# A change to a kernel

A Trainium2 kernel in raw Bass. Each change is traced through the code before it is run; then its result is given, and at the end why.

## The inputs

From the reference program:

~~~python
kernel_name = 'mk_xattn_seq_d2_seqx_r4_78c51e'
~~~

The reference program's inputs, by name, type and shape:

~~~text
x: float32 [8, 256, 256]
ctx_1024: float32 [8, 77, 256]
mask_Bx1x1xS2_if1: int32 [8, 1, 1, 77]
mask_BxSxS2_ik1: int32 [8, 256, 77]
L0_xattn_wv: float32 [16, 16]
L0_xattn_wk: float32 [16, 16]
L0_xattn_wq: float32 [16, 16]
L0_xattn_w_out: float32 [256, 256]
L0_xattn_b_out: float32 [256]
L0_xattn_g1: float32 [256]
L0_xattn_beta1: float32 [256]
L0_xattn_w_ff1: float32 [256, 1024]
L0_xattn_b_ff1: float32 [1024]
L0_xattn_w_ff2: float32 [1024, 256]
L0_xattn_b_ff2: float32 [256]
L0_xattn_g2: float32 [256]
L0_xattn_beta2: float32 [256]
L1_xattn_W_Q: float32 [256, 256]
L1_xattn_W_K: float32 [256, 256]
L1_xattn_W_V: float32 [256, 256]
L1_xattn_W_O: float32 [256, 256]
L1_xattn_gamma: float32 [256]
L1_xattn_beta: float32 [256]
~~~

## The kernel

This version passes the check below. Parts that the changes do not touch are left out, as marked.

~~~python
from contextlib import ExitStack
import concourse.bass as bass
from concourse import mybir
F32 = mybir.dt.float32
F32R = mybir.dt.float32r
BF16 = mybir.dt.bfloat16
I32 = mybir.dt.int32
ALU = mybir.AluOpType
ACT = mybir.ActivationFunctionType
AX_X = mybir.AxisListType.X
P = 128
B = 8
S = 256
KEYS = 77
E = 256
FF = 1024
HEADS = 16
HD = E // HEADS
QT = S // P
EC = E // P
FC = FF // P
HH = HEADS // EC
UNITS = QT * EC
BANKS = 2
BH = HH // BANKS
# ... lines 26 to 31 stand in the diff
EPS = 1e-5
SCALE = (1.0 / float(E) ** 0.5, 1.0 / float(HD) ** 0.5)
def nth(batch, per, k=0):
    return batch * per + (k + 1)
def build(nc, d, out):
    ctx = ExitStack()
    with ctx:
        def sb(name, shape, dt=F32):
            return ctx.enter_context(nc.sbuf_tensor(name, shape, dt))
        def pb(name, shape, dt=F32):
            return ctx.enter_context(nc.psum_tensor(name, shape, dt))
        def sem(name):
            return ctx.enter_context(nc.semaphore(name))
        def pair(name):
            return [sem(f"{name}_l0"), sem(f"{name}_l1")]
# ... lines 47 to 52 stand in the diff
        g1c, beta1c, g2c, beta2c = (cols[:, EC * n:EC * n + EC] for n in range(4))
        b_ff1c = cols[:, 4 * EC:]
        shift_cols = sb("shift_cols", [P, FC + EC])
        h_shift, q_shift = shift_cols[:, 0:FC], shift_cols[:, FC:]
        b_out_r, g1_r, beta1_r, b_ff2_r, g2_r, beta2_r, gamma_r, beta_r = (rows[:, n, :] for n in range(8))
        beta1_ff2_r = sb("beta1_ff2_r", [P, E])
        wk_rep = sb("wk_rep", [HD, P])
# ... lines 60 to 66 stand in the diff
        w2 = sb("w2", [P, FC, E])
        w1_s = sb("w1_s", [P, 2, EC, FF], F32R)
        w2_s = sb("w2_s", [P, 2, FC, E], F32R)
        wq1 = sb("wq1", [P, EC, E])
        wq1_s = sb("wq1_s", [P, 2, EC, E], F32R)
        wk1 = sb("wk1", [P, EC, E])
        wv1 = sb("wv1", [P, EC, E])
        wo1 = sb("wo1", [P, EC, E])
# ... lines 75 to 88 stand in the diff
        diff = sb("diff", [P, HH, KEYS])
        prob = sb("prob", [P, TCOLS])
        prob_t = sb("prob_t", [P, TCOLS])
        rden = sb("rden", [P, 2 * PAIRS, 2])
        att = [sb(f"att{n}", [P, QT, E]) for n in range(2)]
        att_s = [sb(f"att_s{n}", [P, 2, EC, S], F32R) for n in range(2)]
# ... lines 95 to 98 left out
        rstd = [sb(f"rstd{n}", [P, QT]) for n in range(3)]
        xhat = [sb(f"xhat{n}", [P, QT, E]) for n in range(3)]
        xn_s = [sb(f"xn_s{n}", [P, 2, EC, S], F32R) for n in range(2)]
        x1_res = sb("x1_res", [P, QT, E])
# ... lines 103 to 109 stand in the diff
        p_v = pb("p_v", [P, 512])
        ring = [pb(f"ring{n}", [P, 512]) for n in range(3)]
        pt_flat = p_t[:, :, :].rearrange("p a b -> p (a b)")[:, 0:TCOLS]
        pv_all = p_v[:, 0:2 * PAIRS * PW].rearrange("p (j c) -> p j c", c=PW)
        ld_const = sem("ld_const")
        ld_fold = sem("ld_fold")
# ... lines 116 to 122 left out
        ld_xt = sem("ld_xt")
# ... lines 124 to 133 left out
        g_ready = sem("g_ready")
# ... lines 135 to 148 left out
        k_bd_first = sem("k_bd_first")
        beta1_ff2_ready = sem("beta1_ff2_ready")
        k_mm = pair("k_mm")
        k_a_ready = pair("k_a_ready")
        k_b_ready = pair("k_b_ready")
        x_a_ready = sem("x_a_ready")
        x_b_ready = sem("x_b_ready")
# ... lines 156 to 159 left out
        scores_mm = pair("scores_mm")
# ... lines 161 to 188 left out
        q_a_ready = sem("q_a_ready")
        q_b_ready = sem("q_b_ready")
        o_ready = sem("o_ready")
        block = ctx.enter_context(nc.Block())
        def iterations(eng, body, last_tail):
            body(0, 0, None, None)
            body(1, 1, 0, None)
            with eng.Fori(2, B - 1) as i:
                body(i, i, i - 1, i - 2)
            body(B - 1, B - 1, B - 2, B - 3)
            body(B, None, B - 1, B - 2)
            last_tail(B - 1)
        def more(b):
            return b is not None and not (isinstance(b, int) and b + 1 >= B)
# ... lines 203 to 205 left out
        def _(sp):
            def of_batch(a, b):
                return a[bass.ds(b * P, P)] if not isinstance(b, int) else a[b * P:b * P + P]
            def load_ctx_t(layer, b):
                sp.dma_start(ctx_t[layer][:], of_batch(d["ctx_t"], b)).then_inc(ld_ctx_t[layer], 16)
            def load_mask(layer, b):
                sp.dma_start(m_i[layer][:], of_batch(d["mask0" if layer == 0 else "mask1"], b)).then_inc(ld_mask[layer], 16)
# ... lines 213 to 218 stand in the diff
            sp.dma_start(ctx_ab[:], of_batch(d["ctx_ab"], 0)).then_inc(ld_ctx_ab, 16)
            sp.dma_start(wv_rep[:], d["wv_rep"]).then_inc(ld_wout, 16)
            sp.dma_start(w_out[:], d["w_out"]).then_inc(ld_wout, 16)
            sp.dma_start(cols[:], d["cols"]).then_inc(ld_rows, 16)
            sp.dma_start(w1[:], d["w1"]).then_inc(ld_w1, 16)
            sp.dma_start(rows[:], d["rows"]).then_inc(ld_rows, 16)
            sp.dma_start(x_n[:], of_batch(d["x_n"], 0)).then_inc(ld_xn, 16)
            sp.dma_start(w2[:], d["w2"]).then_inc(ld_w2, 16)
            sp.dma_start(wq1[:], d["wq1"]).then_inc(ld_qo1w, 16)
            sp.dma_start(wo1[:], d["wo1"]).then_inc(ld_qo1w, 16)
            sp.dma_start(wk1[:], d["wk1"]).then_inc(ld_kv1w, 16)
# ... lines 230 to 236 stand in the diff
                    sp.wait_ge(bias_ready[0], nth(b, 1))
                    load_mask(0, b + 1)
                    sp.wait_ge(v_bd_ready[0], nth(b, 1))
                    sp.dma_start(ctx_ab[:], of_batch(d["ctx_ab"], b + 1)).then_inc(ld_ctx_ab, 16)
                if b is not None:
                    if p is not None:
                        sp.wait_ge(k_mm[1], nth(p, 1))
                        sp.wait_ge(v1_mm, nth(p, 2, 1))
                    load_ctx_t(1, b)
                    if p is not None:
                        sp.wait_ge(bias_ready[1], nth(p, 1))
                    load_mask(1, b)
                if t is not None:
                    sp.wait_ge(o_ready, nth(t, 2, 1))
                    sp.dma_start(of_batch(out, t), o_n[:]).then_inc(stored, 16)
                if more(b):
                    sp.wait_ge(y_ready[0], nth(b, 1))
                    sp.dma_start(x_n[:], of_batch(d["x_n"], b + 1)).then_inc(ld_xn, 16)
            def last_tail(b):
                for qt in range(QT):
                    sp.wait_ge(o_ready, nth(b, 2, qt))
                    sp.dma_start(out[b * P:b * P + P, qt], o_n[:, qt]).then_inc(stored, 16)
            iterations(sp, body, last_tail)
            sp.wait_ge(stored, 16 * (B - 1 + QT))
        @block.tensor
        def _(pe):
            q_of = [x_s, q_s]
            def products(o, lhs, rhs, start, stop):
                for n, (l, r) in enumerate(((0, 0), (0, 1), (1, 0))):
                    last = pe.matmul(o, lhs(l), rhs(r), start=start and n == 0, stop=stop and n == 2)
                return last
            def scores(layer, b, u, before):
# ... lines 269 to 278 stand in the diff
                    pe.wait_ge(k_bd_ready[layer], nth(b, 2 * EC, 2 * half + 1))
                for n in range(BANKS):
                    if before is not None:
                        pe.wait_ge(diff_ready[before[0]], nth(before[1], UNITS * BANKS, before[2] * BANKS + n))
# ... lines 283 to 291 stand in the diff
                    pe.wait_ge(prob_t_ready[before[0]], nth(before[1], UNITS, before[2]))
                for j in range(PAIRS):
                    pe.transpose(p_t[:, 0, j * P:(j + 1) * P], prob[:, j * P:(j + 1) * P], ident[:])
                pe.transpose(p_t[:, 1, 0:P], prob[:, PAIRS * P:], ident[:]).then_inc(turned_mm[layer], 1)
            def values(layer, b, u, before):
                half = u % EC
# ... lines 298 to 300 left out
                if half == 0 and before is not None:
                    pe.wait_ge(att_ready[before[0]], nth(before[1], QT, before[2] // EC))
                for j in range(PAIRS):
                    pe.matmul(pv_all[:, half * PAIRS + j, :], prob_t[:, j * P:(j + 1) * P],
                              v_bd[layer][:, 0, half * PAIRS + j, :], start=(half == 0 and j == 0), stop=False,
                              skip_group_check=True)
                pe.matmul(pv_all[:, half * PAIRS:(half + 1) * PAIRS, :], prob_t[:, PAIRS * P:],
                          v_bd[layer][:, 1, half * PAIRS:(half + 1) * PAIRS, :], start=False, stop=True,
                          skip_group_check=True).then_inc(pv_mm[layer], 1)
            def keys(layer, b, bank):
# ... lines 311 to 322 stand in the diff
                for c in range(EC):
                    last = pe.matmul(bank[:, part * E:(part + 1) * E], ctx_t[1][:, c, part * P:(part + 1) * P], wv1[:, c, :],
                                     start=(c == 0), stop=(c == EC - 1))
                last.then_inc(v1_mm, 1)
            def turn_rows(src, bank):
                for c in range(EC):
                    for qt in range(QT):
                        last = pe.transpose(bank[:, c * S + qt * P:c * S + (qt + 1) * P],
                                            src[:, qt, c * P:(c + 1) * P], ident[:])
                return last
            def to_rows(lhs, w, chunks, bank, qt):
                for c in range(chunks):
                    last = products(bank[:, qt * E:(qt + 1) * E], lambda l: lhs[:, l, c, qt * P:(qt + 1) * P],
                                    lambda r: w[:, r, c, :], c == 0, c == chunks - 1)
                return last
            def to_columns(w, m, rhs, o):
                for c in range(EC):
                    last = products(o, lambda l: w[:, l, c, m * P:(m + 1) * P], lambda r: rhs[:, r, c, :],
                                    c == 0, c == EC - 1)
                return last
            def attention_out(layer, b, bank):
                pe.wait_ge(att_ready[layer], nth(b, QT, QT - 1))
                turn_rows(att[layer], bank).then_inc(att_t_mm[layer], 1)
            def project(layer, b, bank):
                pe.wait_ge(att_b_ready[layer], nth(b, 1))
                for qt in range(QT):
                    last = to_rows(att_s[layer], (w_vout_s, wo1_s)[layer], EC, bank, qt)
                last.then_inc(proj_mm[layer], 1)
            def normed_to_columns(n, b, bank):
                pe.wait_ge(xhat_ready[n], nth(b, QT, QT - 1))
                turn_rows(xhat[n], bank).then_inc(x_t_mm[n], 1)
            def ff1(b, g, bank):
                if g == 0:
                    pe.wait_ge(xn_b_ready[0], nth(b, 1))
                for f in (2 * g, 2 * g + 1):
                    last = to_columns(w1_s, f, xn_s[0], bank[:, (f % 2) * S:(f % 2 + 1) * S])
                last.then_inc(h_mm, 1)
            def query_1(b, bank):
                pe.wait_ge(xn_b_ready[1], nth(b, 1))
                for m in range(EC):
                    last = to_columns(wq1_s, m, xn_s[1], bank[:, m * S:(m + 1) * S])
                last.then_inc(q_mm, 1)
            def fold_shift(w, beta, chunks, bank):
                for m in chunks:
                    for c in range(EC):
# ... lines 368 to 374 stand in the diff
            pe.wait_ge(ident_b_ready, 1)
            pe.wait_ge(ld_const, 16)
            def body(i, b, p, t):
# ... lines 378 to 392 left out
                if p is None and t is None:
# ... lines 394 to 396 left out
                    for c in range(EC):
                        last = pe.matmul(ring[1][:, c * E:(c + 1) * E], wv_bd[:], w_out[:, c, :], start=True, stop=True)
                    last.then_inc(wvout_mm, 1)
# ... lines 400 to 412 left out
                else:
                    s_(0)
                    t_(0)
                    if p is not None:
                        pe.wait_ge(k_b_ready[1], nth(p, 1))
# ... lines 418 to 453 left out
                if more(b):
                    if t is not None:
                        pe.wait_ge(att_b_ready[1], nth(t, 1))
                    elif p is not None:
                        pe.wait_ge(shift_ready, 2)
                    keys(0, b + 1, ring[2])
                v_(4)
                s_(4)
                if b is None:
                    project(1, t, ring[0])
                    s_(5)
                    t_(5)
                    s_(6)
                    v_(5)
                    t_(6)
# ... lines 469 to 472 left out
                else:
# ... lines 474 to 478 left out
                        attention_out(0, b, ring[1])
                    if not later(b):
                        fold_shift(w1, beta1c, range(3, 5), ring[0])
                    if t is not None:
                        if not later(t):
                            pe.wait_ge(wo1_b_ready, 1)
                        project(1, t, ring[0])
                    s_(5)
                    t_(5)
                    if b is not None:
                        if more(b):
                            pe.wait_ge(k_b_ready[0], nth(b + 1, 1))
# ... lines 491 to 513 left out
            def last_tail(b):
                def turn_tile(qt, bank):
                    pe.wait_ge(att_ready[1], nth(b, QT, qt))
                    for c in range(EC):
                        last = pe.transpose(bank[:, c * P:(c + 1) * P], att[1][:, qt, c * P:(c + 1) * P], ident[:])
                    last.then_inc(att_t_mm[1], 1)
                def project_tile(qt, bank):
                    pe.wait_ge(att_b_ready[1], nth(b, 1, qt))
                    to_rows(att_s[1], wo1_s, EC, bank, qt).then_inc(proj_mm[1], 1)
# ... lines 523 to 530 left out
        @block.vector
        def _(dve):
            def bias_of(layer, b):
                dve.wait_ge(ld_mask[layer], 16 * b + 16)
# ... lines 535 to 541 stand in the diff
            def split(dst, src, done, count):
                dve.tensor_copy(dst[0], src).then_inc(done, 1)
                dve.wait_ge(done, count)
                dve.tensor_tensor(dst[1], src, dst[0].bitcast(F32), ALU.subtract).then_inc(done, 1)
            def low_scaled_weight(split, w, g, c, a_ready, done):
                dve.wait_ge(a_ready, c + 1)
# ... lines 548 to 567 stand in the diff
            dve.tensor_tensor(wv_bd[:].rearrange("p (h c) -> p h c", h=HH), wv_rep[:].rearrange("p (h c) -> p h c", h=HH),
                              by_head, ALU.mult).then_inc(wv_bd_ready, 1)
            dve.wait_ge(ld_v_mask, 16)
            for layer in range(2):
                dve.tensor_copy(v_bd[layer][:, :, :, 2 * HD:], v_mask[:, :, :, 2 * HD:]).then_inc(ones_ready, 1)
            dve.wait_ge(ones_ready, 2)
            def shifted(layer, b, u, before):
                four = p_s[:, :, 0:BH * KEYS].rearrange("p n (h k) -> p n h k", h=BH)
                for n in range(BANKS):
                    dve.wait_ge(scores_mm[layer], nth(b, UNITS * BANKS, u * BANKS + n))
                    dve.tensor_reduce(neg_max[:, n * BH:(n + 1) * BH], four[:, n], AX_X, ALU.max, negate=True)\
# ... lines 579 to 581 left out
                for n in range(BANKS):
                    dve.wait_ge(max_ready[layer], nth(b, UNITS * BANKS, u * BANKS + n))
                    dve.tensor_tensor(diff[:, n * BH:(n + 1) * BH], four[:, n],
                                      neg_max[:, n * BH:(n + 1) * BH].unsqueeze(2).to_broadcast((P, BH, KEYS)), ALU.add)\
                       .then_inc(diff_ready[layer], 1)
            def normalise(layer, b, qt):
                dve.wait_ge(pv_mm[layer], nth(b, UNITS, qt * EC + EC - 1))
                dve.reciprocal(rden[:], pv_all[:, :, 2 * HD:]).then_inc(rden_ready[layer], 1)
                dve.wait_ge(rden_ready[layer], nth(b, QT, qt))
                dve.tensor_tensor(att[layer][:, qt, :].rearrange("p (j h c) -> p j h c", h=2, c=HD),
                                  pv_all[:, :, 0:2 * HD].rearrange("p j (h c) -> p j h c", h=2),
                                  rden[:].unsqueeze(3).to_broadcast((P, 2 * PAIRS, 2, HD)), ALU.mult)\
                   .then_inc(att_ready[layer], 1)
            def residual_sum(n, b, bank, res):
                dve.tensor_tensor(ysum[n][:].rearrange("p q e -> p (q e)"), bank[:], res[:].rearrange("p q e -> p (q e)"),
                                  ALU.add).then_inc(y_ready[n], 1)
# ... lines 598 to 604 left out
            def sum_and_stats_1(b, qt):
                dve.wait_ge(ff2_mm, nth(b, QT, qt))
                dve.tensor_tensor(ysum[1][:, qt, :], ring[qt][:, qt * E:(qt + 1) * E], x1_res[:, qt, :], ALU.add)\
# ... lines 608 to 612 left out
            def normed(n, b):
                dve.wait_ge(rstd_ready[n], nth(b, 2, 1))
                for qt in range(QT):
                    dve.tensor_scalar(xhat[n][:, qt, :], ysum[n][:, qt, :], mean_var[n][:, qt, 0:1],
                                      rstd[n][:, qt:qt + 1], ALU.subtract, ALU.mult).then_inc(xhat_ready[n], 1)
            def split_hidden(b, g):
                dve.wait_ge(h_ready, nth(b, FC, 2 * g + 1))
# ... lines 620 to 630 stand in the diff
                seq = [(1, t, UNITS - 1) if t is not None else (0, p, UNITS - 1) if p is not None else None] + unit
                def d_(s):
                    if unit[s] is not None:
                        shifted(*unit[s], seq[s])
# ... lines 635 to 643 left out
                if not later(b):
                    low_part(w_vout_s, ring[1][:], wvout_a_ready, 1, wvout_b_ready)
                if t is not None:
                    normalise(1, t, 1)
                if p is not None:
                    if later(p):
                        dve.wait_ge(scores_mm[1], nth(p - 1, UNITS * BANKS, UNITS * BANKS - 1))
# ... lines 651 to 657 left out
                if t is not None:
                    low_part(att_s[1], ring[2][:], att_a_ready[1], nth(t, 1), att_b_ready[1])
                if p is not None:
# ... lines 661 to 663 left out
                    if t is None:
                        dve.wait_ge(shift_mm, 5)
                        dve.tensor_copy(q_shift, ring[2][:, 0:EC]).then_inc(shift_ready, 1)
# ... lines 667 to 673 left out
                if p is not None:
                    low_part(xn_s[1], ring[0][:], xn_a_ready[1], nth(p, 1), xn_b_ready[1])
                if p is not None:
                    low_query(p, ring[0])
                    dve.wait_ge(v1_mm, nth(p, 2, 1))
# ... lines 679 to 685 stand in the diff
                    normalise(0, b, 1)
                d_(4)
# ... lines 688 to 693 stand in the diff
                    residual_sum(0, b, ring[2], x_n)
                    statistics(0, b)
                if t is not None:
                    dve.wait_ge(proj_mm[1], nth(t, 1))
                    dve.wait_ge(x2_res_ready, nth(t, 2, 1))
                    residual_sum(2, t, ring[0], x2_res)
                if not later(b):
# ... lines 701 to 706 stand in the diff
                    for c in range(EC):
                        low_scaled_weight(wq1_s, wq1, g2c, c, wq1_a_ready, wq1_b_ready)
                if p is not None and b is not None:
                    normalise(1, p, 0)
                if t is not None:
                    statistics(2, t)
                if b is not None:
                    low_part(xn_s[0], ring[0][:], xn_a_ready[0], nth(b, 1), xn_b_ready[0])
                d_(7)
                if p is not None and b is None:
                    normalise(1, p, 0)
                if t is not None:
                    if later(t):
# ... lines 720 to 726 stand in the diff
                    tile = slice(qt * P, (qt + 1) * P)
                    dve.tensor_tensor(att_s[1][:, 1, :, tile], bank[:, 0:EC * P].rearrange("p (c q) -> p c q", c=EC),
                                      att_s[1][:, 0, :, tile].bitcast(F32), ALU.subtract).then_inc(att_b_ready[1], 1)
                def sum_tile(qt, bank):
                    dve.wait_ge(proj_mm[1], nth(b, 1, qt))
                    dve.tensor_tensor(ysum[2][:, qt, :], bank[:, qt * E:(qt + 1) * E], x2_res[:, qt, :], ALU.add)\
# ... lines 733 to 737 left out
                def output_tile(qt):
                    dve.scalar_tensor_tensor(xhat[2][:, qt, :], ysum[2][:, qt, :], mean_var[2][:, qt, 0:1], gamma_r,
                                             ALU.subtract, ALU.mult).then_inc(xhat_ready[2], 1)
# ... lines 741 to 743 left out
                    dve.scalar_tensor_tensor(o_n[:, qt, :], xhat[2][:, qt, :], rstd[2][:, qt:qt + 1], beta_r,
                                             ALU.mult, ALU.add).then_inc(o_ready, 1)
# ... lines 746 to 758 left out
        def _(act):
            def exponential(layer, b, u, before):
                act.wait_ge(diff_ready[layer], nth(b, UNITS * BANKS, u * BANKS + 1))
                if before is not None:
                    act.wait_ge(turned_mm[before[0]], nth(before[1], UNITS, before[2]))
                act.activation(prob[:, 0:HH * K_A].rearrange("p (h k) -> p h k", h=HH), diff[:, :, 0:K_A], ACT.Exp,
                               scale=SCALE[layer])
                act.activation(prob[:, HH * K_A:].rearrange("p (h k) -> p h k", h=HH)[:, :, 0:KEYS - K_A],
                               diff[:, :, K_A:], ACT.Exp, scale=SCALE[layer]).then_inc(prob_ready[layer], 1)
            def copy_turned(layer, b, u, before):
                act.wait_ge(turned_mm[layer], nth(b, UNITS, u))
                if before is not None:
                    act.wait_ge(pv_mm[before[0]], nth(before[1], UNITS, before[2]))
# ... lines 772 to 785 stand in the diff
                act.wait_ge(h_mm, nth(b, FC // 2, g))
                for f in (2 * g, 2 * g + 1):
                    act.activation(h_t[:, f, :], bank[:, (f % 2) * S:(f % 2 + 1) * S], ACT.Relu,
# ... lines 789 to 796 stand in the diff
                unit += [(1, p, u) if p is not None else None for u in range(UNITS)]
                older = [(1, t, u) if t is not None else (0, p, u) if p is not None else None for u in (UNITS - 2, UNITS - 1)]
                seq = older + unit
                def c_(s):
# ... lines 801 to 812 left out
                if not later(b):
                    high_part(w_vout_s, ring[1][:], wvout_mm, 1, wvout_a_ready)
# ... lines 815 to 824 left out
                if t is not None:
                    high_part(att_s[1], ring[2][:], att_t_mm[1], nth(t, 1), att_a_ready[1])
# ... lines 827 to 830 left out
                if p is not None:
                    high_part(xn_s[1], ring[0][:], x_t_mm[1], nth(p, 1), xn_a_ready[1])
                e_(3)
                if not later(b):
                    act.wait_ge(ld_w2, 16)
                    act.activation(w2_s[:, 0, 0:FC // 2], w2[:, 0:FC // 2], ACT.Copy).then_inc(w2_a_ready, 1)
                if p is not None:
# ... lines 838 to 846 stand in the diff
                    high_part(att_s[0], ring[1][:], att_t_mm[0], nth(b, 1), att_a_ready[0])
                e_(4)
                c_(5)
                e_(5)
                c_(6)
                e_(6)
                if not later(b):
                    act.wait_ge(ld_qo1w, 32)
                    for c in range(EC):
                        high_scaled_weight(wq1_s, wq1, g2c, c, wq1_a_ready)
                    act.activation(wo1_s[:, 0], wo1[:], ACT.Copy).then_inc(wo1_a_ready, 1)
                if b is not None:
# ... lines 859 to 865 stand in the diff
                    act.wait_ge(att_t_mm[1], nth(b, 1, qt))
                    act.activation(att_s[1][:, 0, :, qt * P:(qt + 1) * P],
                                   bank[:, 0:EC * P].rearrange("p (c q) -> p c q", c=EC), ACT.Copy).then_inc(att_a_ready[1], 1)
                copy_turned(1, b, UNITS - 1, (1, b, UNITS - 2))
                high_tile(0, ring[0])
                high_tile(1, ring[1])
# ... lines 872 to 889 stand in the diff
                pool.tensor_tensor(v_bd[0][:, :, :, 0:2 * HD], ctx_ab[:].rearrange("p a (j c) -> p a j c", c=2 * HD),
                                   v_mask[:, :, :, 0:2 * HD], ALU.mult).then_inc(v_bd_ready[0], 1)
            def inverse_deviation(n, b):
                pool.wait_ge(mv_ready[n], nth(b, QT, QT - 1))
                pool.tensor_tensor(var_eps[n][:], mean_var[n][:, :, 1], eps[:], ALU.add).then_inc(rstd_ready[n], 1)
                pool.wait_ge(rstd_ready[n], nth(b, 2, 0))
                pool.tensor_tensor(rstd[n][:], var_eps[n][:], neg_half[:], ALU.pow).then_inc(rstd_ready[n], 1)
            def gain_and_shift(n, b, dst, g, shift, done):
                pool.wait_ge(xhat_ready[n], nth(b, QT, QT - 1))
                wide = (P, QT, E)
                pool.tensor_tensor(dst[:], xhat[n][:], g.unsqueeze(1).to_broadcast(wide), ALU.mult).then_inc(done, 1)
                pool.wait_ge(done, nth(b, 2, 0))
                pool.tensor_tensor(dst[:], dst[:], shift.unsqueeze(1).to_broadcast(wide), ALU.add).then_inc(done, 1)
# ... lines 903 to 910 stand in the diff
            block_values_0(0)
            pool.wait_ge(ld_rows, 32)
            pool.tensor_tensor(beta1_ff2_r[:], beta1_r, b_ff2_r, ALU.add).then_inc(beta1_ff2_ready, 1)
            pool.wait_ge(beta1_ff2_ready, 1)
            def body(i, b, p, t):
                if p is not None:
                    if later(p):
                        pool.wait_ge(scores_mm[1], nth(p - 1, UNITS * BANKS, UNITS * BANKS - 1))
                    block_keys(1, p)
                if b is not None:
                    pool.wait_ge(ld_xn, 16 * b + 16)
                    pool.tensor_tensor(x_n[:], x_n[:], b_out_r.unsqueeze(1).to_broadcast((P, QT, E)), ALU.add)\
                        .then_inc(xres_ready, 1)
                if not later(b):
                    for n in range(2):
                        chunks = slice(n * FC // 2, (n + 1) * FC // 2)
                        pool.wait_ge(w2_a_ready, n + 1)
                        pool.tensor_tensor(w2_s[:, 1, chunks], w2[:, chunks], w2_s[:, 0, chunks].bitcast(F32), ALU.subtract)\
                            .then_inc(w2_b_ready, 1)
                if p is not None:
# ... lines 931 to 937 stand in the diff
                if more(b):
                    pool.wait_ge(pv_mm[0], nth(b, UNITS, UNITS - 1))
                    block_values_0(b + 1)
# ... lines 941 to 950 left out
                if not later(b):
                    pool.wait_ge(wo1_a_ready, 1)
                    pool.tensor_tensor(wo1_s[:, 1], wo1[:], wo1_s[:, 0].bitcast(F32), ALU.subtract).then_inc(wo1_b_ready, 1)
# ... lines 954 to 957 left out
            def last_tail(b):
                for qt in range(QT):
                    pool.wait_ge(mv_ready[2], nth(b, QT, qt))
                    pool.tensor_tensor(var_eps[2][:, qt:qt + 1], mean_var[2][:, qt, 1:2], eps[:, qt:qt + 1], ALU.add)\
# ... lines 962 to 966 left out
def kernel(**inputs):
    import numpy as np
# ... lines 969 to 971 left out
    a = {k: np.asarray(v) for k, v in inputs.items()}
    x, c = a["x"], a["ctx_1024"]
    def chunks(w):
        return w.reshape(-1, P, w.shape[1]).transpose(1, 0, 2)
    def by_batch(w):
        return w.reshape(B, -1, P, w.shape[2]).transpose(0, 2, 1, 3).reshape(B * P, -1, w.shape[2])
    c_ab = np.zeros((B, P, 2, E), c.dtype)
    c_ab[:, :, 0] = np.tile(c[:, :K_A], (1, 2, 1))
    tail = np.zeros((B, K_B, E), c.dtype)
    tail[:, :KEYS - K_A] = c[:, K_A:]
    c_ab[:, :, 1] = np.tile(tail, (1, HH, 1))
    row = np.arange(P)
    head_mask = (row[:, None] // HD == np.arange(HH)[None, :]).astype(np.float32)
    in_pair = np.concatenate([np.arange(2 * HD) // HD, np.arange(2)])
    v_mask = np.zeros((P, 2, 2 * PAIRS, PW), np.float32)
    v_mask[:, 0] = (in_pair[None, None, :] == (row // K_A)[:, None, None])
    head = 2 * (np.arange(2 * PAIRS) % PAIRS)[:, None] + in_pair[None, :]
    v_mask[:, 1] = (head[None] == (row // K_B)[:, None, None]) & ((row % K_B) < KEYS - K_A)[:, None, None]
# ... lines 990 to 997 stand in the diff
        "mask0": np.broadcast_to(a["mask_Bx1x1xS2_if1"][:, 0], (B, P, KEYS)).reshape(B * P, 1, KEYS),
# ... lines 999 to 1004 stand in the diff
        "wk_rep": np.tile(a["L0_xattn_wk"].T, (1, HH)),
        "wq_rep": np.tile(a["L0_xattn_wq"].T, (1, HH)),
        "wv_rep": np.tile(a["L0_xattn_wv"].T, (HH, HH)),
# ... lines 1008 to 1011 left out
        "wk1": chunks(a["L1_xattn_W_K"].T),
# ... lines 1013 to 1015 left out
    arrays = {f"in_{k}": np.ascontiguousarray(v) for k, v in arrays.items()}
    nc = bacc.Bacc("TRN2", target_bir_lowering=False, num_devices=1)
    d = {k[3:]: nc.dram_tensor(k, v.shape, mb.dt.from_np(v.dtype), kind="ExternalInput").ap() for k, v in arrays.items()}
    out = nc.dram_tensor("out", (B * P, QT, E), F32, kind="ExternalOutput").ap()
# ... lines 1020 to 1022 left out
    return o.reshape(B, P, QT, E).transpose(0, 2, 1, 3).reshape(B, S, E)
~~~

## The check

Each version is built for the chip and then run in the instruction-level simulator with its race detector on. The run must end, and the outputs must be finite and agree with the reference within bounds. A version can fail by a data race, a semaphore race, a deadlock, NaN or inf, wrong values, a read of memory that it has not written, or a refusal by the build. The simulator fills memory that was never written with NaN and refuses most reads of bytes that still belong to an earlier tile.

## Change 1, to the kernel above

~~~diff
--- before.py
+++ after.py
@@ -26,6 +26,7 @@
 K_A = 64
 K_B = 16
 PAIRS = HH // 2
+SIDE = BH * HD
 PW = 2 * HD + 2
 TCOLS = HH * (K_A + K_B)
 MASKED = -1.0e20
@@ -47,6 +48,7 @@
         ident = sb("ident", [P, P])
         ident_b = sb("ident_b", [P, P], BF16)
         head_mask = sb("head_mask", [P, HH])
+        side_mask = sb("side_mask", [P, BH])
         v_mask = sb("v_mask", [P, 2, 2 * PAIRS, PW])
         cols = sb("cols", [P, 4 * EC + FC])
         rows = sb("rows", [P, 8, E])
@@ -60,7 +62,7 @@
         wq_rep = sb("wq_rep", [HD, P])
         wv_rep = sb("wv_rep", [P, P])
         wv_bd = sb("wv_bd", [P, P])
-        g_bd = sb("g_bd", [P, P])
+        g_bd = sb("g_bd", [P, BANKS, 2, SIDE])
         w_out = sb("w_out", [P, EC, E])
         w_vout_s = sb("w_vout_s", [P, 2, EC, E], F32R)
         w1 = sb("w1", [P, EC, FF])
@@ -75,14 +77,14 @@
         wo1_s = sb("wo1_s", [P, 2, EC, E], F32R)
         neg_half = sb("neg_half", [P, QT])
         eps = sb("eps", [P, QT])
-        x_t = sb("x_t", [P, EC, S])
-        x_s = sb("x_s", [P, 2, EC, S], F32R)
+        x_t = sb("x_t", [P, BANKS, EC, S])
+        x_s = sb("x_s", [P, BANKS, EC, S], F32R)
         x_n = sb("x_n", [P, QT, E])
         ctx_t = [sb(f"ctx_t{n}", [P, EC, 2 * P]) for n in range(2)]
         ctx_ab = sb("ctx_ab", [P, 2, E])
         m_i = [sb("m_i0", [P, 1, KEYS], I32), sb("m_i1", [P, QT, KEYS], I32)]
         m_bias = [sb("m_bias0", [P, 1, KEYS], BF16), sb("m_bias1", [P, QT, KEYS], BF16)]
-        k_s = [sb(f"k_s{n}", [P, 2, EC, KEYS], F32R) for n in range(2)]
+        k_s = [sb(f"k_s{n}", [P, 2, EC, BANKS, KEYS], F32R) for n in range(2)]
         k_bd = [sb(f"k_bd{n}", [P, 2, EC, HH, KEYS], F32R) for n in range(2)]
         v_bd = [sb(f"v_bd{n}", [P, 2, 2 * PAIRS, PW]) for n in range(2)]
         neg_max = sb("neg_max", [P, HH])
@@ -103,7 +105,7 @@
         h_t = sb("h_t", [P, FC, S])
         h_s = sb("h_s", [P, 2, FC, S], F32R)
         x2_res = sb("x2_res", [P, QT, E])
-        q_s = sb("q_s", [P, 2, EC, S], F32R)
+        q_s = sb("q_s", [P, BANKS, EC, S], F32R)
         o_n = sb("o_n", [P, QT, E])
         p_s = pb("p_s", [P, 2, 512])
         p_t = pb("p_t", [P, 2, 512])
@@ -213,6 +215,7 @@
             sp.dma_start(wk_rep[:], d["wk_rep"]).then_inc(ld_fold, 16)
             sp.dma_start(wq_rep[:], d["wq_rep"]).then_inc(ld_fold, 16)
             sp.dma_start(head_mask[:], d["head_mask"]).then_inc(ld_fold, 16)
+            sp.dma_start(side_mask[:], d["side_mask"]).then_inc(ld_fold, 16)
             load_ctx_t(0, 0)
             load_mask(0, 0)
             sp.dma_start(v_mask[:], d["v_mask"]).then_inc(ld_v_mask, 16)
@@ -230,7 +233,7 @@
             sp.dma_start(wv1[:], d["wv1"]).then_inc(ld_kv1w, 16)
             def body(i, b, p, t):
                 if more(b):
-                    sp.wait_ge(x_b_ready, nth(b, 1))
+                    sp.wait_ge(x_b_ready, nth(b, 2, 1))
                     sp.dma_start(x_t[:], of_batch(d["x_t"], b + 1)).then_inc(ld_xt, 16)
                     sp.wait_ge(k_mm[0], nth(b, 1))
                     load_ctx_t(0, b + 1)
@@ -269,10 +272,10 @@
                 qt, half = u // EC, u % EC
                 if u == 0:
                     if layer == 0:
-                        pe.wait_ge(x_b_ready, nth(b, 1))
-                    else:
-                        pe.wait_ge(q_b_ready, nth(b, 1))
+                        pe.wait_ge(x_b_ready, nth(b, 2, 1))
                     pe.wait_ge(bias_ready[layer], nth(b, 1))
+                if layer == 1 and qt == 0:
+                    pe.wait_ge(q_b_ready, nth(b, EC * BANKS, half * BANKS + 1))
                 if layer == 0 and not later(b) and u == 0:
                     pe.wait_ge(k_bd_first, 2)
                 elif qt == 0:
@@ -283,9 +286,10 @@
                     o = p_s[:, n, 0:BH * KEYS]
                     bias = m_bias[layer][:, qt if layer else 0, :].unsqueeze(1).to_broadcast((P, BH, KEYS))
                     pe.matmul(o, ident_b[:], bias, start=True, stop=False)
-                    products(o, lambda l: q_of[layer][:, l, half, qt * P:(qt + 1) * P],
-                             lambda r: k_bd[layer][:, r, half, n * BH:(n + 1) * BH, :], False, True)\
-                        .then_inc(scores_mm[layer], 1)
+                    for r in range(2):
+                        last = pe.matmul(o, q_of[layer][:, n, half, qt * P:(qt + 1) * P],
+                                         k_bd[layer][:, r, half, n * BH:(n + 1) * BH, :], start=False, stop=(r == 1))
+                    last.then_inc(scores_mm[layer], 1)
             def turn(layer, b, u, before):
                 pe.wait_ge(prob_ready[layer], nth(b, UNITS, u))
                 if before is not None:
@@ -311,12 +315,13 @@
                 pe.wait_ge(ld_ctx_t[layer], 16 * b + 16)
                 c_t = ctx_t[layer][:, :, K_A:K_A + KEYS]
                 for m in range(EC):
-                    o = bank[:, m * KEYS:(m + 1) * KEYS]
                     if layer == 0:
-                        last = pe.matmul(o, g_bd[:], c_t[:, m, :], start=True, stop=True)
+                        for n in range(BANKS):
+                            last = pe.matmul(bank[:, (m * BANKS + n) * KEYS:(m * BANKS + n + 1) * KEYS],
+                                             g_bd[:, n].rearrange("p r c -> p (r c)"), c_t[:, m, :], start=True, stop=True)
                     else:
                         for c in range(EC):
-                            last = pe.matmul(o, wk1[:, c, m * P:(m + 1) * P], c_t[:, c, :],
+                            last = pe.matmul(bank[:, m * KEYS:(m + 1) * KEYS], wk1[:, c, m * P:(m + 1) * P], c_t[:, c, :],
                                              start=(c == 0), stop=(c == EC - 1))
                 last.then_inc(k_mm[layer], 1)
             def values_1(b, part, bank):
@@ -368,7 +373,7 @@
                         last = pe.matmul(bank[:, m:m + 1], w[:, c, m * P:(m + 1) * P], beta[:, c:c + 1],
                                          start=(c == 0), stop=(c == EC - 1))
                 last.then_inc(shift_mm, 1)
-            pe.wait_ge(ld_fold, 16 * 3)
+            pe.wait_ge(ld_fold, 16 * 4)
             pe.matmul(ring[0][:, 0:P], wk_rep[:], wq_rep[:], start=True, stop=True).then_inc(g_mm, 1)
             pe.wait_ge(g_ready, 1)
             keys(0, 0, ring[2])
@@ -535,7 +540,20 @@
                 dve.tensor_scalar(m_bias[layer][:], m_i[layer][:], float(layer), MASKED, ALU.is_equal, ALU.mult)\
                    .then_inc(bias_ready[layer], 1)
             def flat(a):
-                return a.rearrange("p c q -> p (c q)")
+                return a.rearrange("p c q -> p (c q)") if len(a.shape) == 3 else a.rearrange("p c n q -> p (c n q)")
+            def low_x(b, n):
+                dve.wait_ge(x_a_ready, nth(b, 1))
+                dst = slice((1 - n) * SIDE, (2 - n) * SIDE)
+                dve.tensor_tensor(x_s[dst, n], x_t[dst, n], x_s[dst, n].bitcast(F32), ALU.subtract).then_inc(x_b_ready, 1)
+            def low_keys_1(b, bank):
+                dve.wait_ge(k_a_ready[1], nth(b, 1))
+                k = bank[:, 0:EC * KEYS].rearrange("p (c k) -> p c k", c=EC)
+                for n in range(BANKS):
+                    src = slice(n * SIDE, (n + 1) * SIDE)
+                    for r in range(2):
+                        last = dve.tensor_tensor(k_s[1][r * SIDE:(r + 1) * SIDE, 1, :, n, :], k[src],
+                                                 k_s[1][src, 0, :, n, :].bitcast(F32), ALU.subtract)
+                last.then_inc(k_b_ready[1], 1)
             def low_part(split, src, a_ready, count, done):
                 dve.wait_ge(a_ready, count)
                 dve.tensor_tensor(flat(split[:, 1]), src, flat(split[:, 0]).bitcast(F32), ALU.subtract).then_inc(done, 1)
@@ -548,20 +566,26 @@
                 dve.scalar_tensor_tensor(split[:, 1, c, :], w[:, c, :], g[:, c:c + 1], split[:, 0, c, :].bitcast(F32),
                                          ALU.mult, ALU.subtract).then_inc(done, 1)
             def copy_keys_0(n, ready):
-                wide = (P, HH, KEYS)
+                wide = (P, BANKS, BH, KEYS)
                 dve.wait_ge(ready, 1)
-                dve.tensor_tensor(k_bd[0][:, n, 0], k_s[0][:, n, 0, :].bitcast(F32).unsqueeze(1).to_broadcast(wide),
-                                  head_mask[:].unsqueeze(2).to_broadcast(wide), ALU.mult).then_inc(k_bd_first, 1)
+                dve.tensor_tensor(k_bd[0][:, n, 0].rearrange("p (n h) k -> p n h k", n=BANKS),
+                                  k_s[0][:, n, 0].bitcast(F32).unsqueeze(2).to_broadcast(wide),
+                                  side_mask[:].unsqueeze(1).unsqueeze(3).to_broadcast(wide), ALU.mult).then_inc(k_bd_first, 1)
             dve.memset(prob[:, HH * K_A:], 0.0).then_inc(pad_ready, 1)
-            dve.wait_ge(ld_fold, 16 * 3)
+            dve.wait_ge(ld_fold, 16 * 4)
             by_head = head_mask[:].unsqueeze(2).to_broadcast((P, HH, HD))
             dve.wait_ge(g_mm, 1)
-            dve.tensor_tensor(g_bd[:].rearrange("p (h c) -> p h c", h=HH), ring[0][:, 0:P].rearrange("p (h c) -> p h c", h=HH),
-                              by_head, ALU.mult).then_inc(g_ready, 1)
+            for r in range(2):
+                last = dve.tensor_tensor(g_bd[:, :, r].rearrange("p n (h c) -> p n h c", h=BH),
+                                         ring[0][:, 0:P].rearrange("p (n h c) -> p n h c", n=BANKS, h=BH),
+                                         by_head.rearrange("p (n h) c -> p n h c", n=BANKS), ALU.mult)
+            last.then_inc(g_ready, 1)
             dve.wait_ge(ld_const, 16)
             dve.tensor_copy(ident_b[:], ident[:]).then_inc(ident_b_ready, 1)
             bias_of(0, 0)
-            low_part(k_s[0], ring[2][:, 0:EC * KEYS], k_a_ready[0], 1, k_b_ready[0])
+            for n in range(BANKS):
+                low_x(0, n)
+            low_part(k_s[0], ring[2][:, 0:EC * BANKS * KEYS], k_a_ready[0], 1, k_b_ready[0])
             copy_keys_0(0, k_a_ready[0])
             copy_keys_0(1, k_b_ready[0])
             dve.wait_ge(ld_wout, 32)
@@ -620,11 +644,12 @@
                 split([flat(h_s[:, n, 2 * g:2 * g + 2]) for n in range(2)], flat(h_t[:, 2 * g:2 * g + 2]),
                       h_split, nth(b, FC, 2 * g))
             def low_query(b, bank):
-                dve.wait_ge(q_a_ready, nth(b, 1))
                 for m in range(EC):
-                    last = dve.scalar_tensor_tensor(q_s[:, 1, m, :], bank[:, m * S:(m + 1) * S], q_shift[:, m:m + 1],
-                                                    q_s[:, 0, m, :].bitcast(F32), ALU.add, ALU.subtract)
-                last.then_inc(q_b_ready, 1)
+                    dve.wait_ge(q_a_ready, nth(b, EC, m))
+                    for n in range(BANKS):
+                        src, dst = (slice(r * SIDE, (r + 1) * SIDE) for r in (n, 1 - n))
+                        dve.scalar_tensor_tensor(q_s[dst, n, m, :], bank[src, m * S:(m + 1) * S], q_shift[src, m:m + 1],
+                                                 q_s[src, n, m, :].bitcast(F32), ALU.add, ALU.subtract).then_inc(q_b_ready, 1)
             def body(i, b, p, t):
                 unit = [(0, b, u) if b is not None else None for u in range(UNITS)]
                 unit += [(1, p, u) if p is not None else None for u in range(UNITS)]
@@ -679,7 +704,7 @@
                     dve.tensor_tensor(v_bd[1][:, :, :, 0:2 * HD], ring[1][:].rearrange("p (a j c) -> p a j c", a=2, c=2 * HD),
                                       v_mask[:, :, :, 0:2 * HD], ALU.mult).then_inc(v_bd_ready[1], 1)
                 if more(b):
-                    low_part(k_s[0], ring[2][:, 0:EC * KEYS], k_a_ready[0], nth(b + 1, 1), k_b_ready[0])
+                    low_part(k_s[0], ring[2][:, 0:EC * BANKS * KEYS], k_a_ready[0], nth(b + 1, 1), k_b_ready[0])
                     dve.wait_ge(scores_mm[0], nth(b, UNITS * BANKS, UNITS * BANKS - 1))
                     bias_of(0, b + 1)
                 if b is not None:
@@ -688,6 +713,8 @@
                 if b is not None:
                     low_part(att_s[0], ring[1][:], att_a_ready[0], nth(b, 1), att_b_ready[0])
                 d_(5)
+                if more(b):
+                    low_x(b + 1, 0)
                 if b is not None:
                     dve.wait_ge(proj_mm[0], nth(b, 1))
                     dve.wait_ge(xres_ready, nth(b, 1))
@@ -701,6 +728,8 @@
                     dve.wait_ge(shift_mm, 4)
                     dve.tensor_tensor(h_shift, ring[0][:, 0:FC], b_ff1c, ALU.add).then_inc(shift_ready, 1)
                 d_(6)
+                if more(b):
+                    low_x(b + 1, 1)
                 if b is not None:
                     normed(0, b)
                 if not later(b):
@@ -720,7 +749,7 @@
                         dve.wait_ge(o_ready, nth(t - 1, 2, 1))
                     normed(2, t)
                 if b is not None:
-                    low_part(k_s[1], ring[1][:, 0:EC * KEYS], k_a_ready[1], nth(b, 1), k_b_ready[1])
+                    low_keys_1(b, ring[1])
             def last_tail(b):
                 def low_tile(qt, bank):
                     dve.wait_ge(att_a_ready[1], nth(b, 1, qt))
@@ -772,14 +801,30 @@
                 act.activation(prob_t[:], pt_flat, ACT.Copy).then_inc(prob_t_ready[layer], 1)
             def high_part(split, src, produced, count, done):
                 act.wait_ge(produced, count)
-                act.activation(split[:, 0].rearrange("p c q -> p (c q)"), src, ACT.Copy).then_inc(done, 1)
+                a = split[:, 0]
+                act.activation(a.rearrange("p c q -> p (c q)") if len(a.shape) == 3 else a.rearrange("p c n q -> p (c n q)"),
+                               src, ACT.Copy).then_inc(done, 1)
+            def high_x(b):
+                act.wait_ge(ld_xt, 16 * b + 16)
+                act.activation(x_s[:].rearrange("p n c q -> p (n c q)"), x_t[:].rearrange("p n c q -> p (n c q)"), ACT.Copy)\
+                   .then_inc(x_a_ready, 1)
+            def high_keys_1(b, bank):
+                act.wait_ge(k_mm[1], nth(b, 1))
+                k = bank[:, 0:EC * KEYS].rearrange("p (c k) -> p c k", c=EC)
+                for n in range(BANKS):
+                    for r in range(2):
+                        last = act.activation(k_s[1][r * SIDE:(r + 1) * SIDE, 0, :, n, :], k[n * SIDE:(n + 1) * SIDE], ACT.Copy)
+                last.then_inc(k_a_ready[1], 1)
             def high_query(b, bank):
                 act.wait_ge(q_mm, nth(b, 1))
                 if not later(b):
                     act.wait_ge(shift_ready, 2)
                 for m in range(EC):
-                    last = act.activation(q_s[:, 0, m, :], bank[:, m * S:(m + 1) * S], ACT.Identity, bias=q_shift[:, m:m + 1])
-                last.then_inc(q_a_ready, 1)
+                    for n in range(BANKS):
+                        src = slice(n * SIDE, (n + 1) * SIDE)
+                        last = act.activation(q_s[src, n, m, :], bank[src, m * S:(m + 1) * S], ACT.Identity,
+                                              bias=q_shift[src, m:m + 1])
+                    last.then_inc(q_a_ready, 1)
             def high_scaled_weight(split, w, g, c, done):
                 act.activation(split[:, 0, c, :], w[:, c, :], ACT.Copy, scale=g[:, c:c + 1]).then_inc(done, 1)
             def hidden(b, g, bank):
@@ -789,8 +834,8 @@
                                    bias=h_shift[:, f:f + 1]).then_inc(h_ready, 1)
             act.dma_start(x_t[:], d["x_t"][0:P]).then_inc(ld_xt, 16)
             act.dma_start(ident[:], d["ident"]).then_inc(ld_const, 16)
-            high_part(x_s, x_t[:].rearrange("p c q -> p (c q)"), ld_xt, 16, x_a_ready)
-            high_part(k_s[0], ring[2][:, 0:EC * KEYS], k_mm[0], 1, k_a_ready[0])
+            high_x(0)
+            high_part(k_s[0], ring[2][:, 0:EC * BANKS * KEYS], k_mm[0], 1, k_a_ready[0])
             act.wait_ge(pad_ready, 1)
             def body(i, b, p, t):
                 unit = [(0, b, u) if b is not None else None for u in range(UNITS)]
@@ -838,9 +883,9 @@
                     high_query(p, ring[0])
                 c_(4)
                 if more(b):
-                    high_part(k_s[0], ring[2][:, 0:EC * KEYS], k_mm[0], nth(b + 1, 1), k_a_ready[0])
+                    high_part(k_s[0], ring[2][:, 0:EC * BANKS * KEYS], k_mm[0], nth(b + 1, 1), k_a_ready[0])
                     act.wait_ge(scores_mm[0], nth(b, UNITS * BANKS, UNITS * BANKS - 1))
-                    high_part(x_s, x_t[:].rearrange("p c q -> p (c q)"), ld_xt, 16 * b + 32, x_a_ready)
+                    high_x(b + 1)
                 if not later(b):
                     act.activation(w2_s[:, 0, FC // 2:], w2[:, FC // 2:], ACT.Copy).then_inc(w2_a_ready, 1)
                 if b is not None:
@@ -859,7 +904,7 @@
                     high_part(xn_s[0], ring[0][:], x_t_mm[0], nth(b, 1), xn_a_ready[0])
                 c_(7)
                 if b is not None:
-                    high_part(k_s[1], ring[1][:, 0:EC * KEYS], k_mm[1], nth(b, 1), k_a_ready[1])
+                    high_keys_1(b, ring[1])
                 e_(7)
             def last_tail(b):
                 def high_tile(qt, bank):
@@ -872,18 +917,16 @@
             iterations(act, body, last_tail)
         @block.gpsimd
         def _(pool):
-            def low_x(b):
-                pool.wait_ge(x_a_ready, nth(b, 1))
-                pool.tensor_tensor(x_s[:, 1], x_t[:], x_s[:, 0].bitcast(F32), ALU.subtract).then_inc(x_b_ready, 1)
             def block_keys(layer, b):
-                wide = (P, HH, KEYS)
+                wide = (P, BANKS, BH, KEYS)
                 first = layer == 0 and not later(b)
                 for c in range(first, EC):
                     for n in range(2):
                         if c == first:
                             pool.wait_ge((k_a_ready, k_b_ready)[n][layer], nth(b, 1))
-                        pool.tensor_tensor(k_bd[layer][:, n, c], k_s[layer][:, n, c, :].bitcast(F32).unsqueeze(1).to_broadcast(wide),
-                                           head_mask[:].unsqueeze(2).to_broadcast(wide), ALU.mult)\
+                        pool.tensor_tensor(k_bd[layer][:, n, c].rearrange("p (n h) k -> p n h k", n=BANKS),
+                                           k_s[layer][:, n, c].bitcast(F32).unsqueeze(2).to_broadcast(wide),
+                                           side_mask[:].unsqueeze(1).unsqueeze(3).to_broadcast(wide), ALU.mult)\
                             .then_inc(k_bd_ready[layer], 1 + first)
             def block_values_0(b):
                 pool.wait_ge(ld_ctx_ab, 16 * b + 16)
@@ -903,8 +946,7 @@
             pool.memset(neg_half[:], -0.5).then_inc(half_ready, 1)
             pool.memset(eps[:], EPS).then_inc(half_ready, 1)
             pool.wait_ge(half_ready, 2)
-            low_x(0)
-            pool.wait_ge(ld_fold, 16 * 3)
+            pool.wait_ge(ld_fold, 16 * 4)
             block_keys(0, 0)
             pool.wait_ge(ld_v_mask, 16)
             pool.wait_ge(ones_ready, 2)
@@ -931,7 +973,6 @@
                     inverse_deviation(1, p)
                 if more(b):
                     pool.wait_ge(scores_mm[0], nth(b, UNITS * BANKS, UNITS * BANKS - 1))
-                    low_x(b + 1)
                     block_keys(0, b + 1)
                 if b is not None:
                     inverse_deviation(0, b)
@@ -990,8 +1031,9 @@
     vectors = ("b_out", "g1", "beta1", "b_ff2", "g2", "beta2")
     row_vectors = [a[f"L0_xattn_{n}"] for n in vectors] + [a["L1_xattn_gamma"], a["L1_xattn_beta"]]
     col_vectors = [a[f"L0_xattn_{n}"].reshape(-1, P).T for n in ("g1", "beta1", "g2", "beta2", "b_ff1")]
+    x_t = np.stack([x.transpose(0, 2, 1).reshape(B, EC, BANKS, SIDE, S).transpose(0, 3, 2, 1, 4)] * 2, axis=1)
     arrays = {
-        "x_t": by_batch(x.transpose(0, 2, 1)),
+        "x_t": x_t.reshape(B * P, BANKS, EC, S),
         "x_n": by_batch(x),
         "ctx_t": by_batch(c_ab.transpose(0, 3, 2, 1).reshape(B, E, 2 * P)),
         "ctx_ab": c_ab.reshape(B * P, 2, E),
@@ -999,6 +1041,7 @@
         "mask1": by_batch(a["mask_BxSxS2_ik1"]),
         "ident": np.eye(P, dtype=np.float32),
         "head_mask": head_mask,
+        "side_mask": (row[:, None] % SIDE // HD == np.arange(BH)[None, :]).astype(np.float32),
         "v_mask": v_mask,
         "rows": np.broadcast_to(np.stack(row_vectors)[None], (P, 8, E)),
         "cols": np.concatenate(col_vectors, axis=1),
~~~

### Trace

1. Hunks in the diff's order.
   - `SIDE = 64`; new `side_mask`. `g_bd` becomes [P,2,2,64], `x_t`/`x_s`/`q_s` become [P,BANKS,EC,S], and `k_s` gains a BANKS dim.
   - SP: a fourth `ld_fold` DMA; the `x_t` reload waits for two `x_b_ready` per batch.
   - PE `scores`: `q_b_ready` is waited per `half`, four counts a batch; two matmuls replace three. `keys(0)` fills 308 columns of `ring[2]`. The fold wait is 64.
   - DVE: `flat` for 4-D, new `low_x` and `low_keys_1`, `copy_keys_0` and `g_bd` rebuilt, `low_query` waits per `m`, `low_x(b+1, n)` after `d_(5)` and `d_(6)`.
   - ACT: `high_part` for 4-D, `high_x`, `high_keys_1`; `high_query` increments `q_a_ready` per `m`.
   - Pool: `low_x` removed, `block_keys` uses `side_mask`. Host: duplicated `x_t`, and `side_mask`.

2. Layout. HH=8, BH=4, HD=16. Host `x_t` at partition r*64+s, bank n, chunk c holds feature c*128+n*64+s. `g_bd[:, n]` flattened (r c) gives output partition r*64+c for feature n*64+c, so layer-0 keys sit in both halves. `side_mask` picks head (row%64)//16. The high part of x lies on side n and the low part on side 1-n. Two matmuls, against high and low keys, give all four products. The values agree.

3. Layer 1 keys. `high_keys_1` writes `k_s[1][r*SIDE:..., 0, :, n, :]` from `k[n*SIDE:...]` for each n and r, so all 128 partitions are written. `low_keys_1` reads `k_s[1][src, 0, :, n, :]`, written with r=n, beside PSUM at the same start. Only the output changes side. Each has [64,2,77] operands and at most one PSUM input. Shapes close.

4. Operand dims. `[P,2,4,77]` and `[P,2,4,16]` have three free dims, as `normalise` already has. `side_mask[:].unsqueeze(1).unsqueeze(3)` broadcasts to the same shape. In `low_x` both SBUF inputs start on `dst`, which avoids the different-quadrant case.

5. Space. The printed SBUF tensors, with three `ysum` of 2,048 bytes presumed from their use, add to 209,130 bytes per partition. The Trainium skill (SBUF) leaves about 208 KiB usable, 212,992 bytes. The hidden statistics appear to be small per-row arrays, so roughly 3 KiB stays free. The exact hidden sizes cannot be summed, and nothing printed shows an overflow.

6. x semaphores. Does any reader of `x_s` run early? For b=0, `low_x(0,0)` and `low_x(0,1)` wait for `x_a_ready` 1 and raise `x_b_ready` to 2; `scores` waits for `nth(0, 2, 1)` = 2. For b=3 the wait is 8. The last batch, 7, waits for 16. `high_x(b+1)` follows `act.wait_ge(scores_mm[0], ...)`, so old reads are over. The SP reload waits for both low parts. DVE's new waits depend on ACT work before `e_(4)`, which does not need the later `d_` calls. No cycle appears.

7. Removed Pool `low_x`. Its wait on `x_a_ready` leaves with it. `block_keys` keeps its own `k_a_ready`/`k_b_ready` waits, and the `scores_mm[0]` wait stays above it.

8. q counts. ACT increments `q_a_ready` twice a batch and DVE waits for 2b+1, then 2b+2. DVE raises `q_b_ready` four times; PE waits for 4b+2 at u=0 and 4b+4 at u=1. Each score reads only its own `half` of `q_s`, so `q_s` itself is safe.

9. Formerly the u=0 wait covered all of `low_query`, and therefore all reads of `ring[0]`. Now u=0 covers only m=0. Does any PE write to `ring[0]` sit between u=0 and u=1 of layer 1? Layer 1 u=0 is `s_(4)`. The steady branch has `attention_out(0, b, ring[1])` before `project(1, t, ring[0])`. That waits for `att_ready[0]` from `normalise(0, b, 1)`, which DVE issues after `low_query(p, ring[0])`. DVE is strict FIFO by the Trainium skill (PSUM), so the steady branch closes.

10. The drain trip `body(B, None, B - 1, B - 2)` has b=None, p=7, t=6. The printed PE lines are `v_(4)`, `s_(4)`, `if b is None:`, `project(1, t, ring[0])`, `s_(5)`. There is no `attention_out` here. `s_(4)` waits for `q_b_ready` 30 (4*7+2), which is m=0 only. `project` waits for `att_b_ready[1]` 7, raised by `low_part(att_s[1], ring[2][:], ...)`, which stands before `low_query` in DVE's body. Its other operands are weights.

11. Could another wait of `s_(4)` cover m=1? `bias_ready[1]` and `k_bd_ready[1]` do not depend on `low_query`. `diff_ready` of an earlier unit is no help: layer 1 p unit 0 is the first unit of this trip, and its `d_(4)` comes after. `v_(4)` emits nothing in this trip, where b is None. Nothing printed orders PE after the m=1 reads.

12. Bytes. DVE's m=1 reads `bank[src, 256:512]` of `ring[0]` for both sides. `project` writes `bank[:, qt * E:(qt + 1) * E]`, columns 0:256 and then 256:512, all partitions, in the same bank. The qt=1 write overlaps those reads, and even the qt=0 write shares the bank and quadrants.

13. A second place, in every trip with p: `q_a_ready` after m=0 releases DVE to read `ring[0]` while ACT still reads columns 256:512 for m=1. The Trainium skill (PSUM) lists reads against reads on one bank and quadrant as collisions. Whether the detector flags this pair is less sure than step 12.

14. Weighing. Layout, counts and space close. The read-read bank overlap arises earlier in the run. The certain fault is the drain trip, where `project` may overwrite `ring[0]` while `low_query` still reads m=1, because the split `q_b_ready` wait no longer guards the bank. Both are unordered PSUM accesses, so the forecast is a data race.

Verdict before the run: it fails with a data race (chance of passing: 6 in 100).

### Result

The version failed with a data race.

~~~text
PsumBankConflict: PSUM bank conflict (core 0): DVE READ(ring0) and the earlier Activation READ(ring0) both use PSUM bank 5, partitions 0-31, and nothing orders them: the earlier instruction is Activation instruction #55 and engine DVE is only synchronized with Activation instructions through #54.
Prior Instruction I-2736 : ACT Activation out=[dt.float32r@q_s_set+256:[[1024, 64], [1, 256]]] in=[dt.float32@ring0_set+256:[[512, 64], [1, 256]], dt.float32@shift_cols_set+9:[[10, 64], [1, 1]], 1, 0] func=ActivationFunctionType.Identity 
Current Instruction I-1955 : DVE TensorScalarPtr wait:S[q_a_ready]>=1 out=[dt.float32r@q_s_set+65536:[[1024, 64], [1, 256]]] in=[dt.float32@ring0_set:[[512, 64], [1, 256]], dt.float32@shift_cols_set+8:[[10, 64], [1, 1]], dt.float32@q_s_set:[[1024, 64], [1, 256]]] op0=AluOpType.add reverse0=False op1=AluOpType.subtract reverse1=False apply_transpose=False is_tensor_scalar_addr=False is_scalar_tensor_tensor=True is_tensor_tensor_scan=False negate_second_output=False  update:S[q_b_ready]++1
~~~

## Trying a fix

Step 13 found the reported pair: DVE I-1955, the m=0 low part, has `S[q_a_ready]>=1`, while Activation #55, I-2736, still reads `ring0_set+256` for m=1. Step 12's `project` overlap is the companion. A full `q_a_ready` wait and a drain-trip `q_b_ready` wait cure both.

~~~diff
--- before.py
+++ after.py
@@ -466,4 +466,5 @@
                 s_(4)
                 if b is None:
+                    pe.wait_ge(q_b_ready, nth(p, EC * BANKS, EC * BANKS - 1))
                     project(1, t, ring[0])
                     s_(5)
@@ -645,6 +646,6 @@
                       h_split, nth(b, FC, 2 * g))
             def low_query(b, bank):
+                dve.wait_ge(q_a_ready, nth(b, EC, EC - 1))
                 for m in range(EC):
-                    dve.wait_ge(q_a_ready, nth(b, EC, m))
                     for n in range(BANKS):
                         src, dst = (slice(r * SIDE, (r + 1) * SIDE) for r in (n, 1 - n))
~~~

DVE now opens `ring[0]` only after all four ACT reads, since the second `q_a_ready` increment follows them in order. In the drain trip PE waits for count 32 before `project`, so every `low_query` read is over. `low_query` precedes `d_(4)` and its m=1 half needs no later PE work, so no cycle appears. A left-out use of a ring bank, or the SBUF total, could still hide a second fault. Chance of passing: 84 in 100.

The patched version passed the check.

The pass confirms that the two waits together remove the reported conflict and leave no other that the check finds; the patched version was not run on a chip. It cures the fault and gives up DVE's m=0 work beside ACT's m=1 work, so the odd `q_a_ready` counts now release nobody. `q_b_ready` stays split. The drain-trip wait was not tested alone. The steady trip still relies on step 9's order.

## Why change 1 failed

The Trainium skill (PSUM) gives the rule: two engines that access one bank and quadrant at the same time collide, even read with read and at disjoint columns. Before the change one `q_a_ready` increment after the `m` loop kept DVE out, and one `q_b_ready` increment kept PE out.

On trn2 the outputs would likely be wrong if the two reads overlap: the skill measured status 1004 and mostly wrong data in colliding reads.

The trace in hindsight. The forecast of a data race was right, and the result settles step 13's doubt about the detector.

Step 14 gives the drain trip more weight than step 13's pair, but the message came from the first `low_query`, with `q_a_ready` at 1. Steps 10 to 12 describe a second hazard, which no run reported. The patched version has an added wait before that `project`, so it lacks that hazard.

Step 9's steady-trip closure rests partly on lines not printed. Step 5 could not sum the hidden sizes, as it says.

To carry over. When one completion semaphore over several accesses to a PSUM bank is split into per-part counts, check whether the released engine can then touch the same bank and quadrant while the first engine is still at its later parts, even if both only read and at disjoint columns.
